# A change to a kernel

A Trainium2 kernel in raw Bass. Each change is traced through the code before it is run; then its result is given, and at the end why.

## The inputs

From the reference program:

~~~python
kernel_name = 'mk_cond_resid_d4_seqx_r4_53b054'
~~~

The reference program's inputs, by name, type and shape:

~~~text
x: float32 [8, 256, 1024]
condB_coeff: float32 [8]
condB_codebook: float32 [8]
itok_B_0_23: int32 [8]
itok_B_4_50: int32 [8]
mask_Bx4096x4096_ik1: int32 [8, 1024, 1024]
L0_cond_W: float32 [1024, 1024]
L0_cond_b: float32 [1024]
L1_cond_weight: float32 [1024, 1024]
L1_cond_scale_log: float32 [1024, 8, 1]
L1_cond_lora_A: float32 [64, 1024]
L1_cond_lora_B: float32 [1024, 64]
L2_cond_W: float32 [1024, 1024]
L2_cond_b: float32 [1024]
L2_cond_lora_As: float32 [32, 1024, 16]
L2_cond_lora_Bs: float32 [32, 16, 1024]
L3_cond_A: float32 [64, 1024, 16]
L3_cond_B: float32 [64, 16, 1024]
~~~

## The kernel

This version passes the check below. Parts that the changes do not touch are left out, as marked.

~~~python
import concourse.bass as bass
from concourse import mybir
from contextlib import ExitStack
F32 = mybir.dt.float32
F32R = mybir.dt.float32r
I32 = mybir.dt.int32
U32 = mybir.dt.uint32
ALU = mybir.AluOpType
ACT = mybir.ActivationFunctionType
AXX = mybir.AxisListType.X
class Order:
    def __init__(self, engine, sem):
# ... lines 13 to 18 left out
    def rebase(self, base):
        self.base, self.n = base, 0
def cond_resid_chain(nc, x, coeff, codebook, tok2, tok3, mask, w0, b0, w1, scale_log, lora_a, lora_b,
                     w2, b2, a2, bb2, a3, bb3, out):
    NB, T, D = x.shape
    P = 128
    KT = D // P
    R = a2.shape[2]
    RL = lora_a.shape[0]
    NBR = NB * R
    TT = T // P
    HALF = D // 2
    HT = KT // 2
    NCB = codebook.shape[0]
    NTH = NCB - 1
    EXT = D + 2 * NBR
    G = KT
    MR = 4
    L1_SCALE, L2_SCALE = 0.5, 2.0
# ... lines 38 to 50 left out
    def at(name, shape, dt, offset):
        return nc.alloc_sbuf_tensor_at(name, shape, dt, offset=offset)
    KB = 1024
    reg_p = base
    reg_ce = reg_p + 64 * KB
    reg_z1 = reg_ce + 16 * KB
# ... lines 57 to 61 left out
    Ph = at("P_hi", [P, KT, D], F32R, reg_p)
    Pl = at("P_lo", [P, KT, D], F32R, reg_p + 32 * KB)
    Ceh = at("C_hi", [P, KT, 2, NB, R], F32R, reg_ce)
    Cel = at("C_lo", [P, KT, 2, NB, R], F32R, reg_ce + 8 * KB)
# ... lines 66 to 77 stand in the diff
    gah = at("ga_hi", [P, D], F32R, reg_p + 16 * KB)
# ... lines 79 to 84 stand in the diff
    Mh = at("m_hi", [P, MR, HALF], F32R, reg_z1 + 32 * KB)
    Ml = at("m_lo", [P, MR, HALF], F32R, reg_z1 + 40 * KB)
    xTh = at("x_t_hi", [P, KT, T], F32R, reg_z1 + 48 * KB)
    xTl = at("x_t_lo", [P, KT, T], F32R, reg_z1 + 56 * KB)
    x1h = at("x1_t_hi", [P, KT, T], F32R, reg_z1 + 64 * KB)
    x1l = at("x1_t_lo", [P, KT, T], F32R, reg_z1 + 72 * KB)
    ring_i = at("mask_ring", [P, MR, D], I32, reg_ring)
    ring_f = at("merged_ring", [P, MR, D], F32, reg_ring)
# ... lines 93 to 95 left out
    w0_out = at("w0_out", [P, D], F32, reg_ring + 8 * KB)
    w0n = at("w0_nat", [P, KT, P], F32, reg_ring + 12 * KB)
    raw = at("w1_raw", [P, 2, HT, P], F32, reg_z3)
    wn = at("w1_norm", [P, 2, HT, P], F32, reg_z3 + 4 * KB)
    term_a = at("term_a", [P, HALF], F32, lo + 28 * KB)
    term_d = at("term_d", [P, HALF], F32, lo + 30 * KB)
    W1h = at("w1_hi", [P, KT, P], F32R, reg_z3 + 8 * KB)
    W1l = at("w1_lo", [P, KT, P], F32R, reg_z3 + 12 * KB)
    acc = at("acc", [P, 2, HALF], F32, reg_z3 + 16 * KB)
# ... lines 105 to 120 left out
    ident = const("ident", [P, P])
# ... lines 122 to 134 left out
    rs = const("scale_recip", [P, KT, G])
    rs_now = const("scale_recip_now", [P, KT])
    yc = const("y_col", [P, 1])
    tok = const("tokens", [P, 2, NB], I32)
    batch_off = const("batch_offset", [P, NB], I32)
    row_no = const("row_number", [P, 1], I32)
    slot_off = const("slot_offset", [P, 2, NB])
    slot_own = const("slot_own", [P, 2])
    rows = const("table_rows", [P, 2], U32)
    with ExitStack() as ctx:
        def sem(name):
            return ctx.enter_context(nc.semaphore(name))
        bank = [ctx.enter_context(nc.psum_tensor(f"bank{i}", [P, 512], F32)) for i in range(3)]
        dps = [ctx.enter_context(nc.psum_tensor(f"delta{i}", [P, D], F32)) for i in range(2)]
        bank += [dps[0][:, 0:512], dps[0][:, 512:1024], dps[1][:, 0:512], dps[1][:, 512:1024]]
        bank += [ctx.enter_context(nc.psum_tensor("bank7", [P, 512], F32))]
        s = {n: sem(n) for n in """small_in late_in lora_b_in lora_a_in w1_in0 w1_in1 a2_in b2_in a3_in b3_in w0_in w0_out_stored g_stored y_stored
# ... lines 152 to 158 stand in the diff
        w0t_in = [sem(f"w0t_in{t}") for t in range(KT)]
        mask_in = [sem(f"mask_in{t}") for t in range(MR)]
        w1_in = [s["w1_in0"], s["w1_in1"]]
        out_stored = [s["out_st0"], s["out_st1"]]
# ... lines 163 to 168 stand in the diff
            def row(v):
                return v.rearrange("(o n) -> o n", o=1)
            sp.dma_start(cb[:, :], row(codebook).broadcast_to([P, NCB])).then_inc(s["small_in"], 16)
            sp.dma_start(sc[:, :, :], scale_log.rearrange("(t p) g o -> p t (g o)", p=P)).then_inc(s["small_in"], 16)
# ... lines 173 to 178 left out
            def raw_next(g, ahead, h):
                src = w1_cols[h, bass.ds(g + ahead, 1)].rearrange("g p t c -> (g p) t c")
# ... lines 181 to 185 left out
            sp.dma_start(w0n[:, :, :], w0_cols[0]).then_inc(s["w0_in"], 16)
            sp.wait_ge(s["tok_in"], 32)
            for b in range(NB):
                slot = sp.value_load(tok[0:1, 0, b:b + 1], min_val=0, max_val=a2.shape[0] - 1)
                sp.dma_start(a2n[:, :, b, :], a2_rows[bass.ds(slot, 1)].rearrange("s p t r -> (s p) t r")).then_inc(s["a2_in"], 16)
# ... lines 191 to 195 left out
            sp.dma_start(cf[:, :], row(coeff).broadcast_to([P, NB])).then_inc(s["late_in"], 16)
            sp.dma_start(b0c[:, :], b0.rearrange("(t p) -> p t", p=P), allow_slow_non_contiguous=True).then_inc(s["late_in"], 16)
            def group(g, load_w1, load_w0):
                if load_w1:
                    for h in range(2):
                        raw_next(g, 3, h)
                if load_w0:
                    src = w0_cols[bass.ds(g + 1, 1)].rearrange("k p t c -> (k p) t c")
                    sp.wait_ge(s["w0_tr"], 2 * g + 2)
                    sp.dma_start(w0n[:, :, :], src).then_inc(s["w0_in"], 16)
                sp.wait_ge(s["w0_evac"], 2 * (g + 1))
                sp.dma_start(w0t_dram[bass.ds(g, 1)].rearrange("k p n -> (k p) n"), w0_out[:, :]).then_inc(s["w0_out_stored"], 16)
            def load_x(b):
                sp.dma_start(xn[:, :, :], x_rows[b] if isinstance(b, int) else x_rows[bass.ds(b, 1)].rearrange("b p t n -> (b p) t n")).then_inc(s["x_in"], 16)
            def load_mask(b, k):
                src = mask_rows[b, k] if isinstance(b, int) else mask_rows[bass.ds(b, 1), k].rearrange("b p n -> (b p) n")
                sp.dma_start(ring_i[:, k % MR], src).then_inc(mask_in[k % MR], 16)
            def load_w0t(k):
                sp.wait_ge(s["p_used"], KT * (G - 1) + k + 1)
                sp.dma_start(w0t[:, k], w0t_dram[k]).then_inc(w0t_in[k], 16)
            group(0, True, True)
# ... lines 217 to 222 stand in the diff
                sp.dma_start(g_dram[:, part, 0], ga[:, :].bitcast(F32)).then_inc(s["g_stored"], 16)
                sp.dma_start(g_dram[:, part, 1], a3p[:, :].bitcast(F32)).then_inc(s["g_stored"], 16)
            sp.wait_ge(s["y_stored"], 16)
# ... lines 226 to 232 stand in the diff
            load_x(0)
            group(G - 2, False, True)
            sp.wait_ge(s["eff_set"], 2 * G)
            load_mask(0, 0)
            load_mask(0, 1)
            sp.wait_ge(s["w0_out_stored"], 16 * (G - 1))
# ... lines 239 to 241 left out
            group(G - 1, False, False)
            for k in range(before_last, G - 1):
                load_w0t(k)
            sp.wait_ge(s["w0_out_stored"], 16 * G)
# ... lines 246 to 248 left out
            def store(b, t):
                for h in range(2):
                    sp.wait_ge(s["out_added"], 4 * b + 2 * t + h + 1)
                    dst = out_rows[b, t, h] if isinstance(b, int) else out_rows[bass.ds(b, 1), t, h].rearrange("b p n -> (b p) n")
                    sp.dma_start(dst, staged[:, h]).then_inc(out_stored[h], 16)
# ... lines 254 to 283 left out
        def _(pool):
# ... lines 285 to 293 left out
            nc.gpsimd.affine_select(out=own[:, :, :], in_=own[:, :, :], compare_op=ALU.is_ge, fill=0.0, base=R - 1,
                                    pattern=[[R, NB], [0, R]], channel_multiplier=-1).then_inc(s["own_set"], 1)
            nc.gpsimd.iota(batch_off[:, :], pattern=[[-R, NB]], base=0, channel_multiplier=0).then_inc(s["numbers_set"], 1)
            nc.gpsimd.iota(row_no[:, :], pattern=[[0, 1]], base=0, channel_multiplier=1).then_inc(s["numbers_set"], 1)
            pool.wait_ge(s["rows_set"], 1)
            nc.gpsimd.indirect_dma_start(b3n[:, :], None, bb3.rearrange("s r n -> (s r) n"),
                                         bass.IndirectOffsetOnAxis(rows[:, 1:2], 0)).then_inc(s["b3_in"], 16)
            nc.gpsimd.indirect_dma_start(b2n[:, :], None, bb2.rearrange("s r n -> (s r) n"),
                                         bass.IndirectOffsetOnAxis(rows[:, 0:1], 0)).then_inc(s["b2_in"], 16)
            step = Order(pool, s["pool_step"])
            def w2_eye(t):
                pool.wait_ge(w2_in[t], 16)
                blk = w2n[:, t, t * P:(t + 1) * P]
                nc.gpsimd.tensor_tensor(blk, blk, ident[:, :], ALU.add).then_inc(s["w2_eye"], 1)
            def sums(q, h):
                n = 2 * q + h
                pl = pooled[:, h]
                for i, (count, part) in enumerate(((2, term_b[:, :]), (4, term_c[:, :]), (5, term_d[:, :]), (6, term_b[:, :]))):
                    pool.wait_ge(s["terms"], 6 * n + count)
                    if i:
                        step.wait()
# ... lines 315 to 331 stand in the diff
            for t in range(5, KT):
                w2_eye(t)
            sums(0, 1)
# ... lines 335 to 357 stand in the diff
                    pool.wait_ge(s["p_ready"], 3 * G)
                    pool.wait_ge(s["p_hi"], 3 * G)
                else:
                    pool.wait_ge(s["u_done"], b)
                for j in range(4):
                    src = (Ceh if j < 3 else Cel)[:, :, :, bass.ds(b, 1), :].rearrange("p k s b r -> p k s (b r)").bitcast(F32)
                    ins = nc.gpsimd.tensor_copy(Cb[:, :, j], src)
                    ins.then_inc(s["c_ready"], 1)
            batch(0, first=True)
            with pool.Fori(1, NB) as b:
                batch(b)
        @block.scalar
        def _(act):
            for i, v in enumerate((tok2, tok3)):
                act.dma_start(tok[:, i], v.rearrange("(o n) -> o n", o=1).broadcast_to([P, NB])).then_inc(s["tok_in"], 16)
            act.wait_ge(s["small_in"], 32)
            nc.scalar.activation(sc[:, :, :], sc[:, :, :], ACT.Exp).then_inc(s["scale_set"], 1)
            def scaled(q, h, first=False):
                if h == 0:
                    if not first:
                        act.wait_ge(s["scaled"], KT * q)
                        act.wait_ge(s["scale_set"], 1)
                    nc.scalar.copy(sc_now[:, :], sc[:, :, bass.ds(q, 1)].rearrange("p t g -> p (t g)")).then_inc(s["scale_now"], 1)
                    act.wait_ge(s["scale_now"], q + 1)
                act.wait_ge(s["pool_added"], 2 * q + h + 1)
                for t in range(HT):
                    blk = pooled[:, h, t * P:(t + 1) * P]
                    nc.scalar.activation(blk, blk, ACT.Copy, scale=sc_now[:, h * HT + t:h * HT + t + 1]).then_inc(s["scaled"], 1)
            def norm(q, h, first=False):
                if h == 0:
                    if not first:
                        act.wait_ge(s["normed"], KT * q)
                    else:
                        act.wait_ge(s["recip_set"], 1)
                    nc.scalar.copy(rs_now[:, :], rs[:, :, bass.ds(q, 1)].rearrange("p t g -> p (t g)")).then_inc(s["rs_now_set"], 1)
                    act.wait_ge(s["rs_now_set"], q + 1)
                act.wait_ge(s["raw_used"], 2 * q + h + 1)
# ... lines 395 to 409 stand in the diff
                        nc.scalar.copy(dst, bank[n][:, :]).then_inc(s["p_hi"], 1)
                    else:
                        act.wait_ge(s["p_used"], KT * (g + 1))
                        dst = Ceh[:, bass.ds(g, 1)].rearrange("p k s b r -> p (k s b r)")
                        nc.scalar.copy(dst, bank[n][:, 0:2 * NBR]).then_inc(s["p_hi"], 1)
            def w0_evac(g, h, first=False):
                act.wait_ge(s["w0_tr"], 2 * g + h + 1)
                if not first:
                    act.wait_ge(s["w0_out_stored"], 16 * g)
                nc.scalar.copy(w0_out[:, h * 512:(h + 1) * 512], bank[7][:, :]).then_inc(s["w0_evac"], 1)
            def w2_hi(t):
                for h in range(2):
                    i = 2 * t + h
                    act.wait_ge(s["w2_tr"], i + 1)
                    nc.scalar.copy(Wh[:, h * HT:(h + 1) * HT, t * P:(t + 1) * P], bank[W2RING[i % 3]][:, :]).then_inc(s["w2_hi"], 1)
            def b3_set(h):
                act.wait_ge(s["b3_tr"], h + 1)
                nc.scalar.copy(b3t[:, h * HT:(h + 1) * HT, :], bank[MISC][:, :]).then_inc(s["b3_set"], 1)
            def b2_set(h):
                act.wait_ge(s["b2_tr"], h + 1)
                nc.scalar.mul(b2t[:, h * HT:(h + 1) * HT, :], bank[MISC][:, :], L2_SCALE).then_inc(s["b2_set"], 1)
# ... lines 431 to 434 left out
            for h in range(2):
                norm(0, h, first=True)
# ... lines 437 to 440 left out
            b3_set(1)
            w2_hi(3)
            b2_set(0)
            w2_hi(4)
# ... lines 445 to 491 stand in the diff
                nc.scalar.activation(ring_f[:, k % MR], ring_i[:, k % MR], ACT.Identity,
                                     bias=now[:, 1:2], scale=now[:, 0:1]).then_inc(s["s_set"], 1)
            def m_hi(b, k, first):
                act.wait_ge(s["v_set"], KT * b + k + 1)
                for h in range(2):
# ... lines 497 to 499 left out
                    nc.scalar.copy(Mh[:, n % MR], ring_f[:, k % MR, h * HALF:(h + 1) * HALF]).then_inc(s["h_set"], 1)
            def x_hi(b, parts=range(4)):
                for i in parts:
                    act.wait_ge(s["t_done"], 4 * b + i + 1)
                    nc.scalar.copy(xTh[:, 2 * i:2 * i + 2, :], bank[6 + i % 2][:, :]).then_inc(s["xt_hi"], 1)
            def batch_now(b):
                nc.scalar.copy(now[:, :], now_tab[:, bass.ds(b, 1), :].rearrange("p b c -> p (b c)")).then_inc(s["now_set"], 1)
# ... lines 507 to 549 left out
        def _(dve):
            step = Order(dve, s["dve_step"])
# ... lines 552 to 592 left out
            def add_delta(q, h, par, first=False):
                n = 2 * q + h
                if not first:
                    dve.wait_ge(s["terms"], 6 * (n - 1))
                dve.wait_ge(w1_in[h], 16 * (q + 1))
                dve.wait_ge(s["delta_done"], n + 1)
                nc.vector.tensor_tensor(wn[:, h], raw[:, h], dps[par][:, h * 512:(h + 1) * 512], ALU.add).then_inc(s["raw_used"], 1)
# ... lines 600 to 602 left out
            def terms_a(q, h, first=False, reused=True):
                n = 2 * q + h
                dve.wait_ge(s["normed"], HT * (n + 1))
                if not first:
                    dve.wait_ge(s["terms"], 6 * n)
                if reused:
                    dve.wait_ge(s["w1_ready"], n - 1)
                step.did(term(h, 0, acc[:, h]))
                step.did(term(h, 1, term_a[:, :]))
                term(h, 3, pooled[:, h]).then_inc(s["terms"], 1)
                if not first:
                    dve.wait_ge(s["pool_step"], 4 * n)
                term(h, 4, term_b[:, :]).then_inc(s["terms"], 1)
            def terms_b(q, h):
                n = 2 * q + h
                step.wait()
                nc.vector.scalar_tensor_tensor(out=acc[:, h], in0=acc[:, h], scalar=cb[:, 0:1], in1=term_a[:, :],
                                               op0=ALU.add, op1=ALU.add).then_inc(s["terms"], 1)
                term(h, 5, term_c[:, :]).then_inc(s["terms"], 1)
                term(h, 6, term_d[:, :]).then_inc(s["terms"], 1)
                dve.wait_ge(s["pool_step"], 4 * n + 1)
                term(h, 2, term_b[:, :]).then_inc(s["terms"], 1)
            def terms(q, h):
                terms_a(q, h)
                terms_b(q, h)
            def effective(q, h, par):
                dve.wait_ge(s["scaled"], HT * (2 * q + h + 1))
                dve.wait_ge(s["eye_done"], q + 1)
# ... lines 631 to 640 stand in the diff
                        hi = Ph[:, bass.ds(g, 1), cols].rearrange("p k n -> p (k n)").bitcast(F32)
                        lo_ = Pl[:, bass.ds(g, 1), cols].rearrange("p k n -> p (k n)")
                        nc.vector.tensor_tensor(lo_, bank[n][:, :], hi, ALU.subtract).then_inc(s["p_ready"], 1)
                    else:
                        hi = Ceh[:, bass.ds(g, 1)].rearrange("p k s b r -> p (k s b r)").bitcast(F32)
                        lo_ = Cel[:, bass.ds(g, 1)].rearrange("p k s b r -> p (k s b r)")
                        nc.vector.tensor_tensor(lo_, bank[n][:, 0:2 * NBR], hi, ALU.subtract).then_inc(s["p_ready"], 1)
            def w2_lo(t):
                for h in range(2):
                    i = 2 * t + h
                    dve.wait_ge(s["w2_hi"], i + 1)
                    dst = slice(h * HT, (h + 1) * HT), slice(t * P, (t + 1) * P)
                    nc.vector.tensor_tensor(Wl[:, dst[0], dst[1]], bank[W2RING[i % 3]][:, :], Wh[:, dst[0], dst[1]].bitcast(F32),
                                            ALU.subtract).then_inc(s["w2_lo"], 1)
            for h in range(2):
                add_delta(0, h, 0, first=True)
            terms_a(0, 0, first=True, reused=False)
            w2_lo(0)
            terms_b(0, 0)
            w2_lo(1)
            terms_a(0, 1, reused=False)
            w2_lo(2)
            terms_b(0, 1)
            w2_lo(3)
            w2_lo(4)
            effective(0, 0, 0)
            w2_lo(5)
            w1_lo(0, 0)
            w2_lo(6)
            for h in range(2):
                add_delta(1, h, 1)
# ... lines 672 to 689 stand in the diff
                    effective(g + 1, 0, 1 - par)
                    w1_lo(g + 1, 0)
                if quant == 2:
                    add_delta(g + 2, 1, par)
                    terms(g + 2, 0)
                if quant:
                    effective(g + 1, 1, 1 - par)
# ... lines 697 to 719 stand in the diff
            group(G - 2, 0, 1)
            def merged(b, k, first):
                if first:
                    dve.wait_ge(w0t_in[k], 16)
                dve.wait_ge(s["s_set"], KT * b + k + 1)
                nc.vector.tensor_tensor(ring_f[:, k % MR], ring_f[:, k % MR], w0t[:, k], ALU.add).then_inc(s["v_set"], 1)
# ... lines 726 to 731 left out
            def x_lo(b, parts=range(4)):
                for i in parts:
# ... lines 734 to 738 left out
            dve.wait_ge(s["p_used"], KT * (G - 1) + 5)
# ... lines 740 to 783 left out
        def _(pe):
            mm = nc.tensor.matmul
            pe.wait_ge(s["ident_set"], 1)
            pe.wait_ge(s["lora_b_in"], 16)
            for h in range(2):
                for t in range(HT):
                    ins = nc.tensor.transpose(bank[5 + h][0:RL, t * P:(t + 1) * P], lbn[:, h * HT + t, :], ident[:, :])
                ins.then_inc(s["lbt_tr"], 1)
            def delta(q, par, first=False):
                for h in range(2):
                    if first:
                        pe.wait_ge(s["lbt_set"], h + 1)
                    else:
                        pe.wait_ge(s["eff_set"], 2 * (q - 2) + h + 1)
                    for t in range(HT):
                        k = h * HT + t
                        ins = mm(dps[par][:, k * P:(k + 1) * P], lbt[:, k * P:(k + 1) * P], la[:, bass.ds(q * P, P)],
                                 start=(t == 0), stop=True, skip_group_check=True)
                    ins.then_inc(s["delta_done"], 1)
            def eye(q, par):
                pe.wait_ge(s["raw_used"], 2 * (q + 1))
# ... lines 805 to 815 stand in the diff
            delta(0, 0, first=True)
            def w2_transpose(t):
                pe.wait_ge(s["w2_eye"], t + 1)
                for h in range(2):
                    i = 2 * t + h
                    if i >= 3:
                        pe.wait_ge(s["w2_lo"], i - 2)
                    for j in range(HT):
                        k = h * HT + j
                        ins = nc.tensor.transpose(bank[W2RING[i % 3]][:, j * P:(j + 1) * P], w2n[:, t, k * P:(k + 1) * P], ident[:, :])
                    ins.then_inc(s["w2_tr"], 1)
            def b3_transpose(h):
# ... lines 828 to 831 left out
                for t in range(HT):
                    k = h * HT + t
                    ins = nc.tensor.transpose(bank[MISC][:, t * P:(t + 1) * P], b3n[:, k * P:(k + 1) * P], ident[:, :])
                ins.then_inc(s["b3_tr"], 1)
            def b2_transpose(h):
# ... lines 837 to 841 left out
                for t in range(HT):
                    k = h * HT + t
                    ins = nc.tensor.transpose(bank[MISC][:, t * P:(t + 1) * P], b2n[:, k * P:(k + 1) * P], ident[:, :])
                ins.then_inc(s["b2_tr"], 1)
            def v_part(k):
                h, j = k // HT, k % HT
                for t in range(KT):
                    ins = mm(bank[VBANK[h]][:, j * P:(j + 1) * P], w2n[:, t, k * P:(k + 1) * P], b3t[:, t],
                             start=(t == 0 and j == 0), stop=(t == KT - 1), skip_group_check=True)
                if j == HT - 1:
                    ins.then_inc(s["v_done"], 1)
            w2_transpose(0)
            w2_transpose(1)
            eye(0, 0)
            b3_transpose(0)
            w2_transpose(2)
            b3_transpose(1)
            delta(1, 1, first=True)
            w2_transpose(3)
            b2_transpose(0)
# ... lines 862 to 876 stand in the diff
            pe.wait_ge(s["b2c_in"], 16)
            for k in range(KT):
# ... lines 879 to 887 stand in the diff
                    for t in range(HT):
                        ins = nc.tensor.transpose(bank[MISC][:, t * P:(t + 1) * P], a3n[:, h * HT + t].rearrange("p b r -> p (b r)"), ident[:, :])
                    ins.then_inc(s["a3_tr"], 1)
                for h in range(2):
                    if h == 0:
                        pe.wait_ge(s["a3_set"], 2)
                        pe.wait_ge(s["b3b2_set"], 1)
                    else:
                        pe.wait_ge(s["gsum_set"], 1)
                    mm(bank[MISC][:, :], b3b2[:, :], a3t[:, h * 512:(h + 1) * 512], start=True, stop=True).then_inc(s["ga_done"], 1)
            def x_transpose(b, i):
# ... lines 899 to 902 left out
                for j in range(2):
                    for t in range(TT):
                        k = 2 * i + j
# ... lines 906 to 954 stand in the diff
                for k in range(KT):
                    for o in range(KT):
                        h = o // HT
# ... lines 958 to 966 left out
                        dst = bank[o // 2][:, (o % 2) * T:(o % 2 + 1) * T]
                        cols = slice((o % HT) * P, (o % HT + 1) * P)
                        mh, ml = Mh[:, n % MR, cols], Ml[:, n % MR, cols]
                        mm(dst, mh, xTh[:, k], start=(k == 0 and o % 2 == 0), stop=False, skip_group_check=True)
                        mm(dst, mh, xTl[:, k], start=False, stop=False, skip_group_check=True)
                        ins = mm(dst, ml, xTh[:, k], start=False, stop=(k == KT - 1), skip_group_check=True)
                        if o % HT == HT - 1:
                            ins.then_inc(s["m_used"], 1)
                        elif k == KT - 1 and o % 2 == 1:
                            ins.then_inc(s["l0_done"], 1)
            def main(b, t, h, ks, first=False):
                o = bank[4 + h][:, :]
                toks = slice(t * P, (t + 1) * P)
                cols = slice(h * HALF, (h + 1) * HALF)
# ... lines 981 to 988 left out
            def rank(b):
                pe.wait_ge(s["c_ready"], 4 * (b + 1))
                for k in range(KT):
                    ck = Cb[:, k].rearrange("p j s r -> p (j s r)")
                    mm(bank[6][:, 0:T], ck, x1h[:, k], start=(k == 0), stop=False)
                    ins = mm(bank[6][:, 0:T], ck, x1l[:, k], start=False, stop=(k == KT - 1))
# ... lines 995 to 1053 left out
~~~

## The check

Each version is built for the chip and then run in the instruction-level simulator with its race detector on. The run must end, and the outputs must be finite and agree with the reference within bounds. A version can fail by a data race, a semaphore race, a deadlock, NaN or inf, wrong values, a read of memory that it has not written, or a refusal by the build. The simulator fills memory that was never written with NaN and refuses most reads of bytes that still belong to an earlier tile.

## Change 1, to the kernel above

~~~diff
--- before.py
+++ after.py
@@ -66,12 +66,12 @@
     w2n = at("w2_nat", [P, KT, D], F32, reg_p)
     lo = reg_p + 32 * KB
     b3n = at("b3_nat", [P, D], F32, lo)
-    b3t = at("b3_t", [P, KT, NBR], F32, lo + 4 * KB)
-    b2n = at("b2_nat", [P, D], F32, lo + 8 * KB)
-    b2t = at("b2_t", [P, KT, NBR], F32, lo + 12 * KB)
+    b3t = at("b3_t", [P, KT, NBR], F32, lo + 12 * KB)
+    b2n = at("b2_nat", [P, D], F32, lo + 24 * KB)
+    b2t = at("b2_t", [P, KT, NBR], F32, lo + 8 * KB)
     a3n = at("a3_nat", [P, KT, NB, R], F32, lo + 16 * KB)
     a3t = at("a3_t", [P, D], F32, lo + 20 * KB)
-    a2n = at("a2_nat", [P, KT, NB, R], F32, lo + 24 * KB)
+    a2n = at("a2_nat", [P, KT, NB, R], F32, lo + 4 * KB)
     lbn = at("lb_nat", [P, KT, RL], F32, lo + 28 * KB)
     own = at("own_batch", [P, NB, R], F32, reg_z3 + 20 * KB)
     b3b2 = at("b3_b2_t", [P, NBR], F32, reg_z3 + 20 * KB + 512)
@@ -79,6 +79,8 @@
     gal = at("ga_lo", [P, D], F32R, reg_p + 20 * KB)
     a3h = at("a3_hi", [P, D], F32R, reg_p + 24 * KB)
     a3l = at("a3_lo", [P, D], F32R, reg_p + 28 * KB)
+    W1h_early = at("w1_hi_early", [P, KT, P], F32R, reg_ce + 4 * KB)
+    W1l_early = at("w1_lo_early", [P, KT, P], F32R, reg_ce + 12 * KB)
     Wh = at("w2_hi", [P, KT, EXT], F32R, reg_z1)
     Wl = at("w2_lo", [P, KT, EXT], F32R, reg_z1 + 40 * KB)
     w0t = at("w0_t", [P, KT, D], F32, reg_z1)
@@ -152,7 +154,7 @@
             ub_in b2row_in x_in g_in recip_set tok_in b2c_in numbers_set rows_set ident_set ident_zero own_a own_b own_set ub_zero
             lbt_tr lbt_set w2_tr w2_hi w2_lo b3_tr b3_set b2_tr b2_set v_done v_hi v_lo bb_done a3_tr a3_set ga_done w2_eye ab_hi ab_lo b3b2_set y_set gsum_set scale_set cb_set coef_set ga_hi ga_lo
             delta_done raw_used eye_done rs_now_set normed terms pool_added scaled acc_ready eff_set w1_hi_set w1_ready
-            p_used p_done p_hi p_ready w0_eye w0_tr w0_evac dve_step pool_step act_step
+            p_used p_done p_hi p_ready w0_tr w0_evac dve_step pool_step act_step
             s_set v_set h_set m_ready m_used l0_done x1_hi x1_ready t_done xt_hi xt_ready u_done u_hi u_ready c_ready
             out_done out_added out_st0 out_st1 lora_pad now_set scale_now""".split()}
         w2_in = [sem(f"w2_in{t}") for t in range(KT)]
@@ -163,6 +165,14 @@
         block = ctx.enter_context(nc.Block())
         W2RING = [0, 1, 2]
         VBANK = [7, 2]
+        def w1_split(q):
+            return (W1h_early, W1l_early) if q in (0, 2) else (W1h, W1l)
+        def w1_free(q, h):
+            if q < 2:
+                return 0
+            if q < 4:
+                return KT * (q - 2) + (h + 1) * HT
+            return KT * (q - 1) + (h + 1) * HT
         MISC = 7
         @block.sync
         def _(sp):
@@ -217,6 +227,7 @@
             sp.wait_ge(s["y_set"], 1)
             sp.dma_start(y_dram.rearrange("b (r o) -> (b r) o", o=1), yc[:, :]).then_inc(s["y_stored"], 16)
             group(1, True, True)
+            group(2, True, True)
             sp.wait_ge(s["ga_hi"], 2)
             sp.wait_ge(s["ga_lo"], 2)
             for part, (ga, a3p) in enumerate(((gah, a3h), (gal, a3l))):
@@ -226,7 +237,7 @@
             sp.wait_ge(s["ub_zero"], 1)
             for q in range(3):
                 sp.dma_start(now_tab[q * 32 + R:q * 32 + 2 * R, :, 2], y_dram.rearrange("b r -> r b"), allow_slow_non_contiguous=True).then_inc(s["ub_in"], 16)
-            with sp.Fori(2, G - 3) as g:
+            for g in range(3, G - 3):
                 group(g, True, True)
             group(G - 3, False, True)
             sp.wait_ge(s["terms"], 6 * 2 * G)
@@ -315,17 +326,11 @@
                     step.did(nc.gpsimd.tensor_tensor(pl, pl, part, ALU.add))
                 step.wait()
                 nc.gpsimd.tensor_tensor(pl, pl, acc[:, h], ALU.add).then_inc(s["pool_added"], 1)
-            def w0_diag(g):
-                pool.wait_ge(s["w0_in"], 16 * g + 16)
-                blk = w0n[:, bass.ds(g, 1), :].rearrange("p k c -> p (k c)")
-                nc.gpsimd.tensor_tensor(blk, blk, ident[:, :], ALU.add).then_inc(s["w0_eye"], 1)
             def group(g, quant):
                 if quant:
                     sums(g + 1, 1)
                 if quant == 2:
                     sums(g + 2, 0)
-                if quant:
-                    w0_diag(g + 1)
             for t in range(5):
                 w2_eye(t)
             sums(0, 0)
@@ -335,23 +340,16 @@
             pool.wait_ge(s["ab_hi"], 1)
             nc.gpsimd.tensor_tensor(Wl[:, :, D:D + NBR], a2n[:, :, :, :].rearrange("p t b r -> p t (b r)"), Wh[:, :, D:D + NBR].bitcast(F32),
                                     ALU.subtract).then_inc(s["ab_lo"], 1)
-            w0_diag(0)
             sums(1, 0)
             group(0, 2)
+            group(1, 2)
+            group(2, 2)
             pool.wait_ge(s["ga_hi"], 1)
             nc.gpsimd.tensor_tensor(a3l[:, :], a3t[:, :], a3h[:, :].bitcast(F32), ALU.subtract).then_inc(s["ga_lo"], 1)
             pool.wait_ge(s["ga_hi"], 2)
             nc.gpsimd.tensor_tensor(gal[:, :], b2n[:, :], gah[:, :].bitcast(F32), ALU.subtract).then_inc(s["ga_lo"], 1)
-            group(1, 2)
-            per = 2 * 2 * 4
-            pairs = (G - 2) // 2
-            start = step.n
-            with pool.Fori(1, pairs) as j:
-                step.rebase(start + j * per - per)
-                group(2 * j, 2)
-                group(2 * j + 1, 2)
-                assert step.n == per
-            step.rebase(start + (pairs - 1) * per)
+            for g in range(3, G - 2):
+                group(g, 2)
             group(G - 2, 1)
             def batch(b, first=False):
                 if first:
@@ -395,15 +393,16 @@
                 for t in range(HT):
                     blk = wn[:, h, t]
                     nc.scalar.activation(blk, blk, ACT.Copy, scale=rs_now[:, h * HT + t:h * HT + t + 1]).then_inc(s["normed"], 1)
-            def w1_hi(q, h, first=False):
+            def w1_hi(q, h):
                 act.wait_ge(s["eff_set"], 2 * q + h + 1)
-                if not first:
-                    act.wait_ge(s["p_used"], KT * (q - 1) + (h + 1) * HT)
-                nc.scalar.copy(W1h[:, h * HT:(h + 1) * HT, :], acc[:, h]).then_inc(s["w1_hi_set"], 1)
-            def p_hi(g, stored=False):
-                if stored:
+                if w1_free(q, h):
+                    act.wait_ge(s["p_used"], w1_free(q, h))
+                dst = w1_split(q)[0][:, h * HT:(h + 1) * HT, :]
+                nc.scalar.copy(dst, acc[:, h]).then_inc(s["w1_hi_set"], 1)
+            def p_hi(g, parts=range(3)):
+                if g == HT:
                     act.wait_ge(s["g_stored"], 64)
-                for n in range(3):
+                for n in parts:
                     if n < 2:
                         act.wait_ge(s["p_done"], 2 * g + n + 1)
                         dst = Ph[:, bass.ds(g, 1), n * 512:(n + 1) * 512].rearrange("p k n -> p (k n)")
@@ -445,47 +444,68 @@
             scaled(0, 0, first=True)
             b2_set(1)
             w2_hi(5)
-            w1_hi(0, 0, first=True)
+            w1_hi(0, 0)
             w2_hi(6)
             scaled(0, 1, first=True)
             w2_hi(7)
             norm(1, 0)
-            w1_hi(0, 1, first=True)
+            w1_hi(0, 1)
             norm(1, 1)
             act.wait_ge(s["a2_in"], 16 * NB)
             nc.scalar.copy(Wh[:, :, D:D + NBR], a2n[:, :, :, :]).then_inc(s["ab_hi"], 1)
-            for h in range(2):
+            def v_hi(h):
                 act.wait_ge(s["v_done"], h + 1)
                 nc.scalar.copy(Wh[:, h * HT:(h + 1) * HT, D + NBR:EXT], bank[VBANK[h]][:, :]).then_inc(s["v_hi"], 1)
-            def group(g, quant, first=False, stored=False, tables=False):
+            def a3_set(h):
+                act.wait_ge(s["a3_tr"], h + 1)
+                nc.scalar.copy(a3t[:, h * 512:(h + 1) * 512], bank[MISC][:, :]).then_inc(s["a3_set"], 1)
+            scaled(1, 0)
+            norm(2, 0)
+            w1_hi(1, 0)
+            norm(2, 1)
+            scaled(1, 1)
+            w1_hi(1, 1)
+            v_hi(0)
+            scaled(2, 0)
+            v_hi(1)
+            norm(3, 0)
+            w1_hi(2, 0)
+            p_hi(0, range(2))
+            w0_evac(0, 0, first=True)
+            p_hi(0, range(2, 3))
+            norm(3, 1)
+            w0_evac(0, 1, first=True)
+            scaled(2, 1)
+            w0_evac(1, 0)
+            w1_hi(2, 1)
+            w0_evac(1, 1)
+            p_hi(1)
+            a3_set(0)
+            def group(g, quant, tables=False):
                 if quant:
                     scaled(g + 1, 0)
-                w0_evac(g, 0, first)
+                if tables:
+                    a3_set(1)
+                    act.wait_ge(s["a3_set"], 2)
+                    nc.scalar.copy(a3h[:, :], a3t[:, :]).then_inc(s["ga_hi"], 1)
+                w0_evac(g, 0)
                 if quant == 2:
                     norm(g + 2, 0)
                 if quant:
                     w1_hi(g + 1, 0)
                 if quant == 2:
                     norm(g + 2, 1)
+                if tables:
+                    act.wait_ge(s["gsum_set"], 2)
+                    nc.scalar.copy(gah[:, :], b2n[:, :]).then_inc(s["ga_hi"], 1)
                 if quant:
                     scaled(g + 1, 1)
-                w0_evac(g, 1, first)
-                p_hi(g, stored)
-                if tables:
-                    for h in range(2):
-                        act.wait_ge(s["a3_tr"], h + 1)
-                        nc.scalar.copy(a3t[:, h * 512:(h + 1) * 512], bank[MISC][:, :]).then_inc(s["a3_set"], 1)
+                w0_evac(g, 1)
+                p_hi(g)
                 if quant:
                     w1_hi(g + 1, 1)
-            group(0, 2, first=True, tables=True)
-            act.wait_ge(s["a3_set"], 2)
-            nc.scalar.copy(a3h[:, :], a3t[:, :]).then_inc(s["ga_hi"], 1)
-            act.wait_ge(s["gsum_set"], 2)
-            nc.scalar.copy(gah[:, :], b2n[:, :]).then_inc(s["ga_hi"], 1)
-            group(1, 2)
-            with act.Fori(1, (G - 2) // 2) as j:
-                group(2 * j, 2, stored=True)
-                group(2 * j + 1, 2)
+            for g in range(2, G - 2):
+                group(g, 2, tables=(g == 2))
             group(G - 2, 1)
             def signs(b, k):
                 act.wait_ge(mask_in[k % MR], 16 * (2 * b + k // MR + 1))
@@ -631,10 +651,13 @@
                 nc.vector.tensor_tensor(acc[:, h], pooled[:, h], dps[par][:, h * 512:(h + 1) * 512], ALU.add).then_inc(s["eff_set"], 1)
             def w1_lo(q, h):
                 dve.wait_ge(s["w1_hi_set"], 2 * q + h + 1)
-                nc.vector.tensor_tensor(W1l[:, h * HT:(h + 1) * HT, :], acc[:, h], W1h[:, h * HT:(h + 1) * HT, :].bitcast(F32),
+                hi, lo_ = w1_split(q)
+                nc.vector.tensor_tensor(lo_[:, h * HT:(h + 1) * HT, :], acc[:, h], hi[:, h * HT:(h + 1) * HT, :].bitcast(F32),
                                         ALU.subtract).then_inc(s["w1_ready"], 1)
-            def p_lo(g):
-                for n in range(3):
+            def p_lo(g, parts=range(3)):
+                if g == HT:
+                    dve.wait_ge(s["ga_lo"], 2)
+                for n in parts:
                     dve.wait_ge(s["p_hi"], 3 * g + n + 1)
                     if n < 2:
                         cols = slice(n * 512, (n + 1) * 512)
@@ -672,18 +695,47 @@
             effective(0, 1, 0)
             w2_lo(7)
             w1_lo(0, 1)
-            terms_a(1, 0)
-            for h in range(2):
+            def v_lo(h):
                 dve.wait_ge(s["v_hi"], h + 1)
                 dst = Wl[:, h * HT:(h + 1) * HT, D + NBR:EXT]
                 nc.vector.tensor_tensor(dst, bank[VBANK[h]][:, :], Wh[:, h * HT:(h + 1) * HT, D + NBR:EXT].bitcast(F32), ALU.subtract).then_inc(s["v_lo"], 1)
+            terms(1, 0)
+            terms(1, 1)
+            add_delta(2, 0, 0)
+            effective(1, 0, 1)
+            w1_lo(1, 0)
+            add_delta(2, 1, 0)
+            terms(2, 0)
+            effective(1, 1, 1)
+            w1_lo(1, 1)
+            v_lo(0)
+            terms(2, 1)
+            v_lo(1)
+            add_delta(3, 0, 1)
+            effective(2, 0, 0)
+            w1_lo(2, 0)
+            add_delta(3, 1, 1)
+            p_lo(0, range(2))
             dve.wait_ge(s["bb_done"], 1)
             nc.vector.tensor_tensor(b3b2[:, :], bank[MISC][:, 0:NBR], own[:, :, :].rearrange("p b r -> p (b r)"), ALU.mult).then_inc(s["b3b2_set"], 1)
             nc.vector.tensor_copy(yc[:, :], bank[MISC][:, NBR:NBR + 1]).then_inc(s["y_set"], 1)
-            terms_b(1, 0)
-            def group(g, par, quant):
+            terms_a(3, 0)
+            p_lo(0, range(2, 3))
+            terms_b(3, 0)
+            effective(2, 1, 0)
+            w1_lo(2, 1)
+            p_lo(1)
+            def gsum(h):
+                dve.wait_ge(s["ga_done"], h + 1)
+                cols = slice(h * 512, (h + 1) * 512)
+                nc.vector.scalar_tensor_tensor(out=b2n[:, cols], in0=b2n[:, cols], scalar=L2_SCALE, in1=bank[MISC][:, :],
+                                               op0=ALU.mult, op1=ALU.add).then_inc(s["gsum_set"], 1)
+            def group(g, par, quant, tables=False):
                 if quant:
                     terms(g + 1, 1)
+                if tables:
+                    for h in range(2):
+                        gsum(h)
                 if quant == 2:
                     add_delta(g + 2, 0, par)
                 if quant:
@@ -697,23 +749,8 @@
                 p_lo(g)
                 if quant:
                     w1_lo(g + 1, 1)
-            group(0, 0, 2)
-            for h in range(2):
-                dve.wait_ge(s["ga_done"], h + 1)
-                cols = slice(h * 512, (h + 1) * 512)
-                nc.vector.scalar_tensor_tensor(out=b2n[:, cols], in0=b2n[:, cols], scalar=L2_SCALE, in1=bank[MISC][:, :],
-                                               op0=ALU.mult, op1=ALU.add).then_inc(s["gsum_set"], 1)
-            group(1, 1, 2)
-            dve.wait_ge(s["ga_lo"], 2)
-            per = 2 * 2 * 2
-            pairs = (G - 2) // 2
-            start = step.n
-            with dve.Fori(1, pairs) as j:
-                step.rebase(start + j * per - per)
-                group(2 * j, 0, 2)
-                group(2 * j + 1, 1, 2)
-                assert step.n == per, step.n
-            step.rebase(start + (pairs - 1) * per)
+            for g in range(2, G - 2):
+                group(g, g % 2, 2, tables=(g == 2))
             dve.wait_ge(s["late_in"], 32)
             nc.vector.tensor_scalar(now_tab[:, :, 0], cf[:, :], 2.0, None, ALU.mult).then_inc(s["coef_set"], 1)
             nc.vector.tensor_scalar(now_tab[:, :, 1], cf[:, :], -1.0, None, ALU.mult).then_inc(s["coef_set"], 1)
@@ -805,11 +842,13 @@
                 mm(dps[par][:, bass.ds(q * P, P)], ident[:, :], ident[:, :], start=False, stop=True, skip_group_check=True).then_inc(s["eye_done"], 1)
             def w0_transpose(g, h, first=False):
                 if h == 0:
-                    pe.wait_ge(s["w0_eye"], g + 1)
+                    pe.wait_ge(s["w0_in"], 16 * (g + 1))
                 if not (first and h == 0):
                     pe.wait_ge(s["w0_evac"], 2 * g + h)
                 for j in range(HT):
                     ins = nc.tensor.transpose(bank[7][:, j * P:(j + 1) * P], w0n[:, h * HT + j, :], ident[:, :])
+                    if g == h * HT + j:
+                        ins = mm(bank[7][:, j * P:(j + 1) * P], ident[:, :], ident[:, :], start=False, stop=True, skip_group_check=True)
                 ins.then_inc(s["w0_tr"], 1)
             pe.wait_ge(s["lora_pad"], 2)
             pe.wait_ge(s["lora_a_in"], 16)
@@ -862,15 +901,32 @@
             w2_transpose(4)
             b2_transpose(1)
             w2_transpose(5)
-            pe.wait_ge(s["w2_eye"], KT)
+            w2_transpose(6)
+            w2_transpose(7)
+            eye(1, 1)
+            delta(2, 0)
+            COLS = [(0, 512), (512, 1024), (1024, EXT)]
+            def comp(n, t, hi, lo_):
+                c0, c1 = COLS[n]
+                o = bank[n][:, 0:c1 - c0]
+                mm(o, hi[:, t], Wh[:, t, c0:c1], start=(t == 0), stop=False)
+                mm(o, hi[:, t], Wl[:, t, c0:c1], start=False, stop=False)
+                ins = mm(o, lo_[:, t], Wh[:, t, c0:c1], start=False, stop=(t == KT - 1))
+                if n == 2:
+                    ins.then_inc(s["p_used"], 1)
+                elif t == KT - 1:
+                    ins.then_inc(s["p_done"], 1)
+            pe.wait_ge(s["w2_lo"], 2 * KT)
+            for n in range(2):
+                for t in range(KT):
+                    if n == 0 and t % HT == 0:
+                        pe.wait_ge(s["w1_ready"], t // HT + 1)
+                    comp(n, t, *w1_split(0))
             pe.wait_ge(s["b2_set"], 2)
-            v_part(0)
-            w2_transpose(6)
-            v_part(1)
-            w2_transpose(7)
-            for k in range(2, HT):
+            for k in range(HT):
                 v_part(k)
-            pe.wait_ge(s["w2_lo"], 15)
+            eye(2, 0)
+            delta(3, 1)
             for k in range(HT, KT):
                 v_part(k)
             pe.wait_ge(s["v_lo"], 1)
@@ -879,9 +935,13 @@
                 mm(bank[MISC][:, 0:NBR], b3t[:, k], b2t[:, k], start=(k == 0), stop=(k == KT - 1), skip_group_check=True)
                 ins = mm(bank[MISC][:, NBR:NBR + 1], b3t[:, k], b2c[:, k:k + 1], start=False, stop=(k == KT - 1), skip_group_check=True)
             ins.then_inc(s["bb_done"], 1)
+            pe.wait_ge(s["v_lo"], 2)
+            pe.wait_ge(s["ab_lo"], 1)
+            for t in range(KT):
+                comp(2, t, *w1_split(0))
             def tables():
                 pe.wait_ge(s["a3_in"], 16 * NB)
-                pe.wait_ge(s["w0_evac"], 2)
+                pe.wait_ge(s["w0_evac"], 4)
                 for h in range(2):
                     if h == 1:
                         pe.wait_ge(s["a3_set"], 1)
@@ -906,49 +966,43 @@
                         c0 = j * T + t * P
                         ins = nc.tensor.transpose(bank[6 + i % 2][:, c0:c0 + P], xn[:, t, k * P:(k + 1) * P], ident[:, :])
                 ins.then_inc(s["t_done"], 1)
-            COLS = [(0, 512), (512, 1024), (1024, EXT)]
-            def group(g, par, quant, first=False, second=False, last=False):
+            def group(g, par, quant, last=False):
                 if quant:
                     eye(g + 1, 1 - par)
                 if quant == 2:
                     delta(g + 2, par)
-                if first:
-                    pe.wait_ge(s["w2_lo"], 2 * KT)
                 for t in range(KT):
                     if t % HT == 0:
                         pe.wait_ge(s["w1_ready"], 2 * g + t // HT + 1)
                     if t in (2, 5):
-                        if first and t == 2:
-                            pe.wait_ge(s["b3b2_set"], 1)
-                            pe.wait_ge(s["y_set"], 1)
-                        if second and t == 2:
+                        if g == 2 and t == 2:
                             pe.wait_ge(s["gsum_set"], 2)
-                        w0_transpose(g, t // HT, first)
+                        w0_transpose(g, t // HT)
                     if last and t >= 6:
                         pe.wait_ge(s["eff_set"], 2 * G)
                         if t == 7:
                             pe.wait_ge(s["w0_evac"], 2 * G)
                         x_transpose(0, t - 6)
-                    for n, (c0, c1) in enumerate(COLS):
-                        if t == 0 and first and n == 2:
-                            pe.wait_ge(s["v_lo"], 2)
-                            pe.wait_ge(s["ab_lo"], 1)
-                        if t == 0 and not first:
+                    for n in range(3):
+                        if t == 0:
                             pe.wait_ge(s["p_ready"], 3 * (g - 1) + n + 1)
-                        o = bank[n][:, 0:c1 - c0]
-                        mm(o, W1h[:, t], Wh[:, t, c0:c1], start=(t == 0), stop=False)
-                        mm(o, W1h[:, t], Wl[:, t, c0:c1], start=False, stop=False)
-                        ins = mm(o, W1l[:, t], Wh[:, t, c0:c1], start=False, stop=(t == KT - 1))
-                        if n == 2:
-                            ins.then_inc(s["p_used"], 1)
-                        elif t == KT - 1:
-                            ins.then_inc(s["p_done"], 1)
-            group(0, 0, 2, first=True)
+                        comp(n, t, *w1_split(g))
+            pe.wait_ge(s["b3b2_set"], 1)
+            pe.wait_ge(s["y_set"], 1)
+            w0_transpose(0, 0, first=True)
+            for t in range(KT):
+                if t % HT == 0:
+                    pe.wait_ge(s["w1_ready"], 2 + t // HT + 1)
+                if t in (1, 3, 6):
+                    n = (t + 1) // 2
+                    w0_transpose(n // 2, n % 2)
+                for n in range(3):
+                    if t == 0:
+                        pe.wait_ge(s["p_ready"], n + 1)
+                    comp(n, t, *w1_split(1))
             tables()
-            group(1, 1, 2, second=True)
-            with pe.Fori(1, (G - 2) // 2) as j:
-                group(2 * j, 0, 2)
-                group(2 * j + 1, 1, 2)
+            for g in range(2, G - 2):
+                group(g, g % 2, 2)
             group(G - 2, 0, 1)
             group(G - 1, 1, 0, last=True)
             def layer0(b, first=False):
~~~

### Trace

1. The hunks in order.
 - SBUF: `b3t` to lo+12K, `b2n` to lo+24K, `b2t` to lo+8K, `a2n` to lo+4K. New `W1h_early` and `W1l_early` at reg_ce+4K and +12K.
 - Semaphores and helpers: `w0_eye` is dropped; `w1_split` and `w1_free` are added.
 - Sync: `group(2)` moves ahead of the g_dram stores; loop g=3..4 is unrolled.
 - Pool: `w0_diag` goes, loops are unrolled, `ga_lo` comes after `group(2, 2)`.
 - Scalar: `w1_hi` and `p_hi` rewritten, groups 0 and 1 written out, tables inside group 2.
 - Vector: `w1_lo`, `p_lo` and the order of groups 0 and 1; `gsum` inside group 2.
 - Tensor: the identity enters bank 7 by matmul; group 0 runs n=0,1 before `v_part`, n=2 after; group 1 has its own loop.

2. Layout. With D=1024, KT=8, NBR=128 (EXT 1280), each moved buffer is 4 KiB. From lo: b3n 0, a2n 4, b2t 8, b3t 12, a3n 16, a3t 20, b2n 24, lbn with term_a/term_d 28. None of the moved buffers overlaps another of these. `Pl[:, g]` lies at lo+4g, so row g buries the buffer at that offset.

3. Does any `p_lo` bury a live buffer?
 - Row 0 is b3n, finished by `b3_transpose`.
 - Row 1 is a2n, read by Scalar (`ab_hi`) and Pool (`ab_lo`). PE waits `ab_lo` 1 before comp n=2 of group 0; `p_lo(1)` follows `p_hi` 4, which follows `p_done` 3. Ordered.
 - Rows 2 and 3 are b2t and b3t, last read by the `bb_done` matmuls, earlier in PE order.
 - Rows 4 to 6 are a3n, a3t, b2n. `if g == HT: dve.wait_ge(s["ga_lo"], 2)` stands at row 4, after Pool has read a3t and b2n.

4. Does `p_hi(0)` bury w2n while `v_part` reads it? Ph row 0 is w2n row 0. Group 0 n=0,1 now finish before `v_part`, so `p_done` 1 and 2 alone would not protect it. Scalar, however, runs `v_hi(1)`, with `act.wait_ge(s["v_done"], h + 1)` = 2, before `p_hi(0, range(2))`. `v_done` 2 sits on the last `v_part` matmul, and the Trainium skill's TensorE page says matmuls complete in program order. This closes. `a3h` and `gah` over w2n rows 6 and 4 come later still, and `p_hi(4)` waits `g_stored` 64.

5. W1 buffers. Early: q=0 and q=2; normal: q=1, then 3, 4 and up. `w1_free(2,0)`=4, `(2,1)`=8: `p_used` counts n=2 of group 0, which PE issues after n=0,1, so all readers are done. `w1_free(3,h)`=12,16 covers group 1. `w1_free(4,h)`=28,32 covers group 3. Right. `w1_lo` inherits the order through `w1_hi_set`. The early pair covers Ceh and Cel rows 4..7; row 4 is written after `p_used` 40. Earlier tenants of reg_ce among the left-out declarations cannot be told.

6. Is the identity addition right? `w0_transpose` issues `mm(..., start=False)` directly after the transpose of block j when g == h*HT+j. The Trainium skill's PSUM page says an fp32 transpose sets the written bits of its outputs, and a matmul without `first_mm` adds where set. The next transpose may clear the bank's bits but keeps the data. The block becomes w0 transposed plus I, the same as before. For g=3, j=3 the increment moves to the matmul, the last one. `w0_in` 16*(g+1) replaces `w0_eye`; the reload waits `w0_tr` 2g+2.

7. Bank 7 and bank 2. `b2_set` 2 precedes v_part(0..3) in bank 7; `v_lo` 1 precedes bb; `b3b2_set` and `y_set` precede `w0_transpose(0,0)`. Then (0,1),(1,0),(1,1) at t=1,3,6 wait `w0_evac` 1,2,3, and tables wait 4. `a3_set` and `gsum_set` separate the table uses, and g=2,t=2 waits `gsum_set` 2. Bank 2: `w2_lo` 16 before v_part(4), `v_lo` 2 before comp n=2. Banks 0,1 in group 1 wait `p_ready` 1 and 2. No unordered pair is found.

8. Could the new queue orders deadlock? Start with q=1.
 - PE `eye(1,1)` needs `raw_used` 4 and `delta(2,0)` needs `eff_set` 1,2, both from earlier Vector work.
 - Vector `terms(1,1)` needs `normed` 16, after Scalar `norm(1,1)`. `add_delta(2,0)` needs `delta_done` 5, met.
 - `effective(1,0)` needs `scaled` 12 from `scaled(1,0)`, which needs Pool `sums(1,0)`. Then `w1_hi(1,0)`, `w1_lo(1,0)`, `add_delta(2,1)`, `norm(2,1)` alternate.
 - `terms(2,0)` needs `normed` 20 and `pool_step` 16, met by `sums(1,1)`.

9. Now the cross between v and q=2. Scalar `v_hi(1)` needs PE `delta(3,1)`, so `eff_set` 3,4; Vector does these before `v_lo(0)`. `v_lo(1)` comes before `add_delta(3,0)`. PE then runs comp n=2 with `ab_lo` met, giving `p_used` 4, for which `w1_hi(2,0)` waits. `effective(2,0)` precedes on Vector with `scaled` 20 and `eye_done` 3. Then `p_hi` 1,2, `p_lo`, b3b2 and y release `w0_transpose(0,0)`. This closes.

10. Rest of group 1. `terms_a(3,0)` needs `normed` 28 and `pool_step` 24 (`sums(2,1)`). PE t=1 gives `w0_tr` 2; sync then loads w0(1) and `w0_in` reaches 32 for t=3. `w0_evac(1,0)` needs `w0_out_stored` 16, after `w0_evac` 2. `w1_hi(2,1)` needs `eff_set` 6, whose `scaled(2,1)` is ahead of it. `p_hi(1)`, `w1_lo(2,1)` and `p_lo(1)` follow.

11. Group 2. Vector `terms(3,1)`, then `gsum`; Scalar `a3_set(1)` comes before `w0_evac(2,0)`, matching PE tables before group 2. Sync `group(2)` loads w1 for q=5, and its waits are met inside Vector, PE and Scalar group 2; `ga_lo` follows Pool `sums(4,0)`, also fed there. So `g_stored` reaches 64 before `p_hi(4)` needs it, as group 3 does not depend on it. Middle trip g=4 and last g=5 use par g%2 and the sums (5,1),(6,0) and (6,1),(7,0) in turn; `group(6)` takes (7,1).

12. acc, wn and dps. `terms(q,h)` waits `w1_ready` n-1, the previous split of that half. `add_delta` n=5 waits `terms` 24, met. `delta(q)` waits `eff_set` of q-2 per half. `own`, at reg_z3+20K, is clear of acc.

13. Weighing. No fault was followed to a failure. The riskiest new access is `p_hi(0, range(2))` over w2n, closed by the `v_done` 2 wait in `v_hi(1)`. What remains open is the reg_ce tenants in left-out lines. The forecast is a pass.

Verdict before the run: it passes the check (chance of passing: 83 in 100).

### Result

The version passed the check. It also gave the right result on a Trainium2 chip.

## Why change 1 passed

A near version deadlocked:

~~~text
DeadlockException: Deadlock detected!
simulate(): machine quiescent with 45 timeline(s) still parked — deadlock:
  core 0 I-1138: parked on SemWait { wait: SyncWait { sync_type: semaphore, id: 172, ant_name: Some("w0_tr"), wait_mode: sem_ge_imm, wait_value: Some(5), wait_reg: None }, receive_overhead_ns: 4 }
  core 0 I-1959: parked on SemWait { wait: SyncWait { sync_type: semaphore, id: 175, ant_name: Some("pool_step"), wait_mode: sem_ge_imm, wait_value: Some(29), wait_reg: None }, receive_overhead_ns: 7 }
[cut]
~~~

From that version to this one:

~~~diff
--- before.py
+++ after.py
@@ -344,9 +344,10 @@
             group(0, 2)
             group(1, 2)
+            group(2, 2)
             pool.wait_ge(s["ga_hi"], 1)
             nc.gpsimd.tensor_tensor(a3l[:, :], a3t[:, :], a3h[:, :].bitcast(F32), ALU.subtract).then_inc(s["ga_lo"], 1)
             pool.wait_ge(s["ga_hi"], 2)
             nc.gpsimd.tensor_tensor(gal[:, :], b2n[:, :], gah[:, :].bitcast(F32), ALU.subtract).then_inc(s["ga_lo"], 1)
-            for g in range(2, G - 2):
+            for g in range(3, G - 2):
                 group(g, 2)
             group(G - 2, 1)
@@ -847,6 +848,6 @@
                 for j in range(HT):
                     ins = nc.tensor.transpose(bank[7][:, j * P:(j + 1) * P], w0n[:, h * HT + j, :], ident[:, :])
-                if g // HT == h:
-                    ins = mm(bank[7][:, (g % HT) * P:(g % HT + 1) * P], ident[:, :], ident[:, :], start=False, stop=True, skip_group_check=True)
+                    if g == h * HT + j:
+                        ins = mm(bank[7][:, j * P:(j + 1) * P], ident[:, :], ident[:, :], start=False, stop=True, skip_group_check=True)
                 ins.then_inc(s["w0_tr"], 1)
             pe.wait_ge(s["lora_pad"], 2)
~~~

The version holds because Pool runs `group(2, 2)` before it waits for `ga_hi`. The placing of Scalar's and Vector's table work inside group 2 makes that order necessary.

In the near version Pool reached `pool.wait_ge(s["ga_hi"], 2)` first. The second `ga_hi` increment follows Scalar's `act.wait_ge(s["gsum_set"], 2)`. Vector issues `gsum` only after `terms(g + 1, 1)`, that is `terms(3, 1)`, n=7. There `dve.wait_ge(s["pool_step"], 4 * n + 1)` is a wait for 29, the value in the message. Step 29 is the first of `sums(3, 1)`, which stood behind Pool's own wait: a closed cycle. The wait for `w0_tr` 5 is Scalar's `w0_evac(2, 0)`, held up because PE's `tables()` waits for `gsum_set` 1 before group 2. The cycle follows from the code, and the message confirms both values.

The second difference is likely a fault too, not run alone: the near version added the identity after all four transposes. If each transpose clears the bank's bits, a late `start=False` matmul overwrites an earlier block (the Trainium skill's PSUM page states the bit rule). Now the matmul directly follows its own block's transpose.

The trace in hindsight. Step 11 decided it: it placed `ga_lo` after Pool's `sums(4,0)` and found group 2 feeding it. It did not follow `pool_step` 29 through `sums(3,1)` to `gsum`, the cycle that the near version met, so the main risk was closed only in part, and step 13 named the w2n access as riskiest instead. Step 6 closed the identity addition by the written bits. Step 5 left the earlier tenants of reg_ce open because lines are left out; the pass shows no fault there in the simulator, and the chip's right result agrees for that run.

To carry over. When work on several in-order queues is moved between groups, take each wait a queue must pass before its next group and check that no increment behind it feeds that wait; here, `ga_hi` 2 against `pool_step` 29.
